# A change to a kernel

A Trainium2 kernel in Tile for eight cores. Each change is traced through the code before it is run; then its result is given, and at the end why.

## The inputs

From the reference program:

~~~python
kernel_name = 'mk_adaln_d1_jaxref_r2_58bae6'
_drawn_inputs = setup_float32
def setup_float32(seed: int=0):
    np.random.seed(seed)
    _w = jnp.asarray
    def _L0_attn_setup():
        import jax, jax.numpy as jnp
        import numpy as np
        B, T, D, H = (4, 512, 512, 16)
        key = jax.random.key(0)
        ks = jax.random.split(key, 7)
        x = jax.random.normal(ks[0], (B, T, D), dtype=jnp.float32)
        scale = 0.02
        Wq = jax.random.normal(ks[1], (D, D), dtype=jnp.float32) * scale
        Wk = jax.random.normal(ks[2], (D, D), dtype=jnp.float32) * scale
        Wv = jax.random.normal(ks[3], (D, D), dtype=jnp.float32) * scale
        bq = jax.random.normal(ks[4], (D,), dtype=jnp.float32) * scale
        bk = jax.random.normal(ks[5], (D,), dtype=jnp.float32) * scale
        bv = jax.random.normal(ks[6], (D,), dtype=jnp.float32) * scale
        temperature = jnp.ones((H, 1, 1), dtype=jnp.float32)
        return {'x': x, 'Wq': Wq, 'bq': bq, 'Wk': Wk, 'bk': bk, 'Wv': Wv, 'bv': bv, 'temperature': temperature}
    _L0_attn_in = _L0_attn_setup()
    def _L0_ffn_setup():
        import jax, jax.numpy as jnp
        import numpy as np
        CAPACITY_FACTOR = 0.5
        key = jax.random.key(0)
        ks = jax.random.split(key, 5)
        B, S, D, F = (4, 2048, 512, 2048)
        scale_in = 1.0 / np.sqrt(D)
        scale_ff = 1.0 / np.sqrt(F)
        return {'hidden_states': jax.random.normal(ks[0], (B, S, D), dtype=jnp.float32), 'w_router': jax.random.normal(ks[1], (D,), dtype=jnp.float32) * scale_in, 'W1': jax.random.normal(ks[2], (D, F), dtype=jnp.float32) * scale_in, 'b1': jnp.zeros((F,), dtype=jnp.float32), 'W2': jax.random.normal(ks[3], (F, D), dtype=jnp.float32) * scale_ff, 'b2': jnp.zeros((D,), dtype=jnp.float32)}
    _L0_ffn_in = _L0_ffn_setup()
    _L0_c = _w((lambda *s: np.random.randn(*s).astype(np.float32) * 0.05)(8, 512))
    _L0_wmod = _w((lambda *s: np.random.randn(*s).astype(np.float32) * 0.05)(512, 6 * 512) * 512 ** (-0.5))
    _d = {'L0_attn_x': _L0_attn_in['x'], 'L0_attn_Wq': _L0_attn_in['Wq'], 'L0_attn_bq': _L0_attn_in['bq'], 'L0_attn_Wk': _L0_attn_in['Wk'], 'L0_attn_bk': _L0_attn_in['bk'], 'L0_attn_Wv': _L0_attn_in['Wv'], 'L0_attn_bv': _L0_attn_in['bv'], 'L0_attn_temperature': _L0_attn_in['temperature'], 'L0_ffn_w_router': _L0_ffn_in['w_router'], 'L0_ffn_W1': _L0_ffn_in['W1'], 'L0_ffn_b1': _L0_ffn_in['b1'], 'L0_ffn_W2': _L0_ffn_in['W2'], 'L0_ffn_b2': _L0_ffn_in['b2'], 'L0_c': _L0_c, 'L0_wmod': _L0_wmod}
    _x0 = _d['L0_attn_x']
    _d['L0_attn_x'] = jax.random.normal(jax.random.fold_in(jax.random.key(0), 1), (8, 1024, 512), dtype=_x0.dtype)
    del _x0
    return _d
def setup_float32(seed=0):
    import zlib
    import numpy as np
    out = dict(_drawn_inputs(seed))
    spreads = {'L0_attn_temperature': (1.0, 0.6), 'L0_ffn_b1': (0.0, 0.8), 'L0_ffn_b2': (0.0, 0.711)}
    factors = {'L0_attn_Wq': 6.634,
     'L0_attn_bq': 8.0,
     'L0_attn_Wk': 7.442,
     'L0_attn_bk': 8.0,
     'L0_attn_Wv': 7.631,
     'L0_attn_bv': 8.0}
    for name, (base, spread) in spreads.items():
        noise = np.random.default_rng([zlib.crc32(name.encode()), seed]).standard_normal(out[name].shape)
        drawn = base * np.exp(spread * noise) if base else spread * noise
        out[name] = jnp.asarray(drawn.astype(out[name].dtype))
    for name, factor in factors.items():
        out[name] = (out[name] * factor).astype(out[name].dtype)
    return out
def setup_inputs():
    return {k: jnp.asarray(v).astype(jnp.bfloat16) for k, v in setup_float32(0).items()}
~~~

## The kernel

This version passes the check below.

~~~python
from concourse import mybir
import concourse.bass as bass
from concourse.mybir import AluOpType as Op, ActivationFunctionType as AF, AxisListType as AX, EngineType as ET
F32 = mybir.dt.float32
BF = mybir.dt.bfloat16
F16 = mybir.dt.float16
NB, H, DH, T, D, F = 8, 16, 32, 1024, 512, 2048
ALL8 = [list(range(8))]
def input_shard_spec():
    ax = ("core_a", "core_b", "hbm")
    return {
        "L0_attn_x": (None, ax, None),
        "L0_attn_temperature": (ax, None, None),
    }
def kernel(tc, ins, outs):
    with (
        tc.sbuf_pool(name="const", bufs=1) as cp,
        tc.sbuf_pool(name="b1", bufs=1) as b1,
        tc.sbuf_pool(name="b2", bufs=2) as b2,
        tc.sbuf_pool(name="b3", bufs=3) as b3,
        tc.sbuf_pool(name="b4", bufs=4) as b4,
        tc.sbuf_pool(name="b5", bufs=5) as b5,
        tc.sbuf_pool(name="ep", bufs=22) as ep,
        tc.sbuf_pool(name="st", bufs=8) as st,
        tc.psum_pool(name="ps", bufs=3) as ps,
        tc.psum_pool(name="pm", bufs=1) as pm,
        tc.tile_pool(name="dr", bufs=1, space=bass.MemoryType.DRAM) as dr,
        tc.tile_pool(name="dr2", bufs=2, space=bass.MemoryType.DRAM) as dr2,
    ):
        Body(tc, tc.nc, ins, outs[0], cp, b1, b2, b3, b4, b5, ep, st, ps, pm, dr, dr2).run()
class Thread:
    def __init__(self, gen):
        self.gen, self.tag, self.bank = gen, None, None
class Body:
    def __init__(self, tc, nc, ins, out, cp, b1, b2, b3, b4, b5, ep, st, ps, pm, dr, dr2):
        self.__dict__.update(locals())
        self.X = ins["L0_attn_x"]
    def free(self, kind):
        self.lock[kind] = None
    def advance(self, t):
        tag = next(t.gen, "end")
        if tag == "end":
            self.threads.remove(t)
        t.tag = tag
    def lights(self, slot=None):
        for t in list(self.threads):
            if t.tag == slot:
                self.advance(t)
    def pick(self, kind, only=None):
        for t in sorted(self.threads, key=lambda t: t.pri):
            if only not in (None, t):
                continue
            tag = (t.tag or "").rstrip("-")
            if tag in (kind, "any") and self.lock[kind] in (None, t):
                self.lock[kind] = t
                t.bank = kind
                cost = 0.3 if t.tag.endswith("-") else 1.0
                self.advance(t)
                return cost
        return 0
    def units(self, budget=2.0):
        budget -= self.pick("mf")
        budget -= self.pick("mp")
        while budget > 0:
            c = self.pick("mf", self.ft) or (self.pick("mp", self.ft) if self.extra else 0)
            if not c:
                return
            budget -= c
    def copy(self, out, in_):
        if self.burst:
            self.nc.vector.tensor_copy(out, in_)
        else:
            self.nc.scalar.activation(out, in_, AF.Copy)
    def spawn(self, gen, pri=1):
        t = Thread(gen)
        t.pri = pri
        self.threads.append(t)
        return t
    def bank(self, kind, dt=F32, shape=(128, 512)):
        return self.pm.tile(list(shape), dt, name=kind)
    def load_wmod(self, s):
        self.wmod[s] = []
        for k in range(0, 4, 2):
            t = self.ep.tile([128, 2, D], BF, name="e")
            self.nc.sync.dma_start(t[:], self.ins["L0_wmod"][k * 128:(k + 2) * 128, s * D:(s + 1) * D].rearrange("(k p) n -> p k n", p=128))
            self.wmod[s] += [t[:, 0, :], t[:, 1, :]]
    def setup(self):
        nc, cp, ins = self.nc, self.cp, self.ins
        sy = nc.sync
        cc = cp.tile([8, D], BF, name="cc")
        sy.dma_start(cc[:], ins["L0_c"][:, :])
        self.load_x(0)
        self.load_wmod(1)
        self.load_wmod(0)
        self.W = {}
        for n in ("Wk", "Wv", "Wq"):
            t = cp.tile([128, 4, D], BF, name=n)
            sy.dma_start(t[:], ins["L0_attn_" + n][:, :].rearrange("(k p) n -> p k n", p=128))
            self.W[n] = t
        self.bm = cp.tile([128, 5, D], BF, name="bm")
        nc.gpsimd.memset(self.bm[:], 0.0)
        for i, n in enumerate(("L0_attn_bv", "L0_ffn_b2", "L0_attn_bq", "L0_attn_bk")):
            sy.dma_start(self.bm[0:1, i, :], ins[n][:].unsqueeze(0))
        sy.dma_start(self.bm[0:1, 4, :], ins["L0_ffn_b1"][3 * D:4 * D].unsqueeze(0))
        self.load_x(1)
        for i in (2, 3, 4, 5):
            self.load_wmod(i)
        tb = cp.tile([128, 2], BF, name="tb")
        nc.scalar.dma_start(tb[:], ins["L0_attn_temperature"][:, :, :].rearrange("h a b -> (h a b)").partition_broadcast(128))
        bk = cp.tile([128, D], BF, name="bk")
        nc.scalar.dma_start(bk[:], ins["L0_attn_bk"][:].partition_broadcast(128))
        idf = self.idf = cp.tile([128, 128], F32, name="idf")
        nc.gpsimd.memset(idf[:], 0.0)
        nc.gpsimd.affine_select(out=idf[:], in_=idf[:], compare_op=Op.not_equal, fill=1.0, base=0,
                                pattern=[[-1, 128]], channel_multiplier=1)
        self.idb = cp.tile([32, 32], BF, name="idb")
        nc.vector.tensor_copy(self.idb[:], idf[0:32, 0:32])
        self.idh = cp.tile([128, 128], F16, name="idh")
        nc.vector.tensor_copy(self.idh[:], idf[:])
        self.mhalf = cp.tile([128, 1], F32, name="mhalf")
        nc.gpsimd.memset(self.mhalf[:], -0.5)
        self.ones_b = cp.tile([128, 128], BF, name="ones_b")
        nc.gpsimd.memset(self.ones_b[:], 1.0)
        self.ones_f = cp.tile([128, 128], F32, name="ones_f")
        nc.gpsimd.memset(self.ones_f[:], 1.0)
        self.tmp = cp.tile([128, 1], F32, name="tmp")
        for q in range(0, 128, 32):
            nc.gpsimd.tensor_copy(self.tmp[q:q + 32, :], tb[q:q + 32, (q // 32) % 2:(q // 32) % 2 + 1])
        self.bkt = cp.tile([128, D], F32, name="bkt")
        nc.gpsimd.tensor_scalar(self.bkt[:], bk[:], self.tmp[:], None, Op.mult)
        pt = self.bank("mf", BF, (128, 4, 8))
        for k in range(4):
            nc.tensor.transpose(pt[:, k, :], cc[:, k * 128:(k + 1) * 128], self.idb[0:8, 0:8])
        P0 = self.ps.tile([128, 2, 512], F32, name="S")
        warm = cp.tile([128, 512], BF, name="warm")
        nc.vector.memset(warm[:], 0.0)
        for _ in range(8):
            nc.tensor.matmul(P0[:, 0, :], warm[:, 0:128], warm[:], start=True, stop=True)
        th = cp.tile([128, 4, 8], F32, name="th")
        nc.scalar.activation(th[:], pt[:], AF.Tanh, scale=0.5)
        c32 = cp.tile([128, 4, 8], F32, name="c32")
        nc.vector.tensor_scalar(c32[:], pt[:], 0.5, None, Op.mult)
        sil = cp.tile([128, 4, 8], F32, name="sil")
        nc.vector.scalar_tensor_tensor(sil[:], th[:], 1.0, c32[:], Op.add, Op.mult)
        cT = self.cT = cp.tile([128, 4, 2, 8], F16, name="cT")
        nc.vector.tensor_copy(cT[:, :, 0, :], sil[:])
        nc.vector.tensor_tensor(cT[:, :, 1, :], sil[:], cT[:, :, 0, :], Op.subtract)
        mv, rs = self.stats(self.xt[0][:])
        xn = self.b1.tile([128, D], F32, name="xn")
        nc.vector.tensor_scalar(xn[:], self.xt[0][:], mv[:, 0:1], rs[:], Op.subtract, Op.mult)
        for s in (1, 0):
            self.mod_bcast(P0[:, s, :], 0, s)
        xm = self.b1.tile([128, D], F32, name="xm")
        nc.vector.scalar_tensor_tensor(xm[:], P0[:, 1, :], 1.0, xn[:], Op.add, Op.mult)
        h0 = self.b2.tile([128, D], F16, name="h16")
        nc.vector.tensor_tensor(h0[:], xm[:], P0[:, 0, :], Op.add)
        return h0
    def mod_bcast(self, p, b, s):
        for k in range(4):
            self.nc.tensor.matmul(p, self.cT[:, k, 0, b:b + 1].broadcast_to([128, 128]), self.wmod[s][k],
                                  start=(k == 0), stop=(k == 3))
    def setup2(self):
        nc, cp, ins = self.nc, self.cp, self.ins
        sy = nc.sync
        self.modd = self.dr.tile([8, 6 * D], F16, name="modd")
        brow = cp.tile([20, 128], BF, name="brow")
        todo = [2, 3, 1, 0, 4, 5]
        for i, s in enumerate(todo):
            p = None
            for v in ((0, 1) if s in (2, 5) else (0,)):
                yield "mf"
                if p is None:
                    p = self.bank("mf")
                for k in range(4):
                    nc.tensor.matmul(p[0:8, :], self.cT[:, k, v, :], self.wmod[s][k],
                                     start=(k == 0 and v == 0), stop=(k == 3 and (v == 1 or s not in (2, 5))))
            yield None
            r = self.b4.tile([8, D], F16, name="modr")
            if s in (1, 4):
                nc.vector.tensor_scalar(r[:], p[0:8, :], 1.0, None, Op.add)
            elif s in (2, 5):
                raw = self.b1.tile([8, D], F32, name="raw")
                ab = self.b1.tile([8, D], F32, name="mab")
                sg = self.b1.tile([8, D], F32, name="msg")
                nc.vector.tensor_copy(raw[:], p[0:8, :])
                nc.gpsimd.tensor_scalar(sg[:], raw[:], 0.0, -0.5, Op.is_ge, Op.add)
                nc.gpsimd.tensor_tensor(ab[:], raw[:], sg[:], Op.mult)
                nc.gpsimd.tensor_scalar(ab[:], ab[:], 4.0, 0.5, Op.mult, Op.max)
                nc.gpsimd.tensor_tensor(r[:], ab[:], sg[:], Op.mult)
            else:
                nc.vector.tensor_copy(r[:], p[0:8, :])
            self.free("mf")
            sy.dma_start(self.modd[:, s * D:(s + 1) * D], r[:])
            self.mod_ready.add(s)
            if i == 1:
                sy.dma_start(brow[0:16, :], ins["L0_ffn_b1"][:].rearrange("(f p) -> f p", p=128))
                sy.dma_start(brow[16:20, :], ins["L0_ffn_w_router"][:].rearrange("(f p) -> f p", p=128))
        yield "mf"
        p = self.bank("mf", BF, (128, 20))
        nc.tensor.transpose(p[:], brow[:], self.idb[0:20, 0:20])
        yield None
        self.bc = cp.tile([128, 20], BF, name="bc")
        nc.vector.tensor_copy(self.bc[:], p[:])
        self.free("mf")
        io = cp.tile([128, 8], F32, name="io")
        nc.gpsimd.iota(io[:], pattern=[[128, 8]], base=0, channel_multiplier=0, allow_small_or_imprecise_dtypes=True)
        self.tie = cp.tile([128, 128], F32, name="tie")
        nc.gpsimd.iota(self.tie[:], pattern=[[1, 2], [2, 64]], base=0, channel_multiplier=0,
                       allow_small_or_imprecise_dtypes=True)
        ioc = cp.tile([128, 1], F32, name="ioc")
        pid = nc.gpsimd.partition_id()
        nc.gpsimd.tensor_scalar(ioc[:], io[:, bass.ds(pid, 1)], 1.0, None, Op.mult)
        nc.gpsimd.tensor_scalar(self.tie[:], self.tie[:], ioc[:], -1e-7, Op.add, Op.mult)
        self.W1 = cp.tile([128, 4, F], BF, name="W1")
        self.W2 = cp.tile([128, 16, D], BF, name="W2")
        for k in range(4):
            yield None
            sy.dma_start(self.W1[:, k, :], ins["L0_ffn_W1"][k * 128:(k + 1) * 128, :])
        for k in range(0, 16, 4):
            yield None
            sy.dma_start(self.W2[:, k:k + 4, :], ins["L0_ffn_W2"][k * 128:(k + 4) * 128, :].rearrange("(k p) n -> p k n", p=128))
        self.w_ready = True
    def load_x(self, b):
        t = self.b4.tile([128, D], BF, name="xt")
        for a in range(2):
            self.nc.sync.dma_start(t[a * 64:(a + 1) * 64, :],
                                   self.X[b, :, :].rearrange("(q a) c -> a q c", a=2)[a])
        self.xt[b] = t
    def load_mod(self, b, part):
        lo, hi = ((0, 2), (2, 5), (5, 6))[part]
        t = (self.b5 if part == 2 else self.b2).tile([128, hi - lo, D], F16, name=f"mod{part}")
        self.nc.sync.dma_start(t[:], self.modd[b, lo * D:hi * D].rearrange("(s c) -> s c", c=D).partition_broadcast(128))
        return t
    def stats(self, src):
        nc, st = self.nc, self.st
        s6 = st.tile([128, 6], F32, name="s6")
        mv = st.tile([128, 2], F32, name="mv")
        rs = st.tile([128, 1], F32, name="rs")
        nc.vector.bn_stats(s6[:], src)
        nc.vector.bn_aggr(mv[:], s6[:])
        nc.gpsimd.tensor_scalar(rs[:], mv[:, 1:2], 1e-5, None, Op.add)
        nc.gpsimd.tensor_tensor(rs[:], rs[:], self.mhalf[:], Op.pow)
        return mv, rs
    def norm(self, src, mv, rs, scale, shift, pool, name, fast=False):
        nc = self.nc
        eng = nc.vector if fast or self.burst else nc.gpsimd
        xn = self.b1.tile([128, D], F32, name="xn")
        eng.tensor_scalar(xn[:], src, mv[:, 0:1], rs[:], Op.subtract, Op.mult)
        xm = self.b1.tile([128, D], F32, name="xm")
        eng.tensor_tensor(xm[:], xn[:], scale, Op.mult)
        h = pool.tile([128, D], F16, name=name)
        eng.tensor_tensor(h[:], xm[:], shift, Op.add)
        return h
    def transposes(self, h):
        p = self.bank("mp", F16, (128, 4, 128))
        for k in range(4):
            self.nc.tensor.transpose(p[:, k, :], h[:, k * 128:(k + 1) * 128], self.idh[:])
        return p
    def prologue(self, b, h=None):
        nc = self.nc
        if b == 1:
            xt = self.xt[1]
            mv, rs = self.stats(xt[:])
            xn = self.b1.tile([128, D], F32, name="xn")
            nc.vector.tensor_scalar(xn[:], xt[:], mv[:, 0:1], rs[:], Op.subtract, Op.mult)
            yield "mp"
            p = self.bank("mp")
            self.mod_bcast(p[:], 1, 1)
            yield None
            xm = self.b1.tile([128, D], F32, name="xm")
            nc.vector.scalar_tensor_tensor(xm[:], p[:], 1.0, xn[:], Op.add, Op.mult)
            self.free("mp")
            yield "mp"
            p = self.bank("mp")
            self.mod_bcast(p[:], 1, 0)
            yield None
            h = self.b2.tile([128, D], F16, name="h16")
            nc.vector.tensor_tensor(h[:], xm[:], p[:], Op.add)
            self.free("mp")
        elif b > 1:
            while not {0, 1} <= self.mod_ready:
                yield None
            xt = self.xt[b]
            m = self.load_mod(b, 0)
            yield "B"
            mv, rs = self.stats(xt[:])
            yield None
            while b in (5, 7) and not self.burst and self.pos in (4, 5, 6):
                yield None
            h = self.norm(xt[:], mv, rs, m[:, 1, :], m[:, 0, :], self.b2, "h16")
            for _ in range(2):
                yield None
        if b == 0:
            self.load_x(2)
            self.load_x(3)
        yield "mp-"
        p = self.transposes(h)
        yield None
        hT = self.b2.tile([128, 4, 128], F16, name="hT")
        self.copy(hT[:], p[:])
        self.free("mp")
        yield "mp"
        p = self.bank("mp")
        for k in range(4):
            nc.tensor.matmul(p[:], hT[:, k, :], self.W["Wk"][:, k, :], start=(k == 0), stop=(k == 3 and b == 0))
        if b > 0:
            nc.tensor.matmul(p[:], self.ones_b[:], self.bm[:, 3, :], start=False, stop=True)
        yield None
        K = self.b2.tile([128, D], F16, name="K")
        if b == 0:
            nc.vector.scalar_tensor_tensor(K[:], p[:], self.tmp[:], self.bkt[:], Op.mult, Op.add)
        elif self.burst:
            nc.vector.tensor_scalar(K[:], p[:], self.tmp[:], None, Op.mult)
        else:
            nc.scalar.activation(K[:], p[:], AF.Copy, scale=self.tmp[:])
        self.free("mp")
        K2 = self.b2.tile([128, D], F16, name="K2")
        if b == 0:
            p = self.ps.tile([128, 2, 512], F32, name="S")[:, 0, :]
            for k in range(4):
                for a in range(2):
                    nc.tensor.matmul(p[a * 64:a * 64 + 64, :], hT[:, k, 64 - a * 64:128 - a * 64], self.W["Wk"][:, k, :],
                                     start=(k == 0), stop=(k == 3), tile_position=(0, a * 64))
            nc.vector.scalar_tensor_tensor(K2[:], p, self.tmp[:], self.bkt[:], Op.mult, Op.add)
        else:
            nc.sync.dma_start(K2[64:128, :], K[0:64, :])
            nc.sync.dma_start(K2[0:64, :], K[64:128, :])
        yield "mp"
        p = self.bank("mp")
        for k in range(4):
            nc.tensor.matmul(p[:], hT[:, k, :], self.W["Wv"][:, k, :], start=(k == 0), stop=False)
        nc.tensor.matmul(p[:], self.ones_b[:], self.bm[:, 0, :], start=False, stop=True)
        yield None
        V = self.b2.tile([128, D], F16, name="V")
        self.copy(V[:], p[:])
        self.free("mp")
        self.blk[b] = dict(K=K, K2=K2, V=V)
        yield "mp"
        p = self.bank("mp", F32, (128, 4, 128))
        for j in range(4):
            for k in range(4):
                nc.tensor.matmul(p[:, j, :], self.W["Wq"][:, k, j * 128:(j + 1) * 128], hT[:, k, :],
                                 start=(k == 0), stop=False)
            nc.tensor.matmul(p[:, j, :], self.bm[:, 2, j * 128:(j + 1) * 128], self.ones_b[:],
                             start=False, stop=True)
        yield None
        qT = self.b2.tile([128, 4, 128], BF, name="qT")
        self.copy(qT[:], p[:])
        self.free("mp")
        self.blk[b]["qT"] = qT
    def s_mm(self, g):
        nc = self.nc
        b, i = divmod(g, 16)
        a, j, h = i // 8, (i // 2) % 4, i % 2
        B = self.blk[b]
        S = self.ps.tile([128, 2, 512], F32, name="S")
        for sh in range(2):
            src = B["K"] if sh == a else B["K2"]
            q = sh * 64 + h * 32
            nc.tensor.matmul(S[:, sh, :], src[q:q + 32, j * 128:(j + 1) * 128], B["V"][q:q + 32, :],
                             start=True, stop=True, tile_position=(q, 0))
        self.S[g] = S
    def s_max(self, g):
        m = self.st.tile([128, 1], F32, name="mx")
        self.nc.vector.tensor_reduce(m[:], self.S[g][:], AX.XY, Op.max, negate=True)
        self.mx[g] = m
    def s_exp(self, g):
        b, i = divmod(g, 16)
        if i == 0:
            self.Z[b] = self.b2.tile([128, 16], F32, name="Z")
            self.E[b] = []
        e = self.ep.tile([128, 2, 512], BF, name="e")
        self.nc.scalar.activation(e[:].rearrange("p a b -> p (a b)"), self.S[g][:].rearrange("p a b -> p (a b)"), AF.Exp,
                                  bias=self.mx[g][:], accum_out=self.Z[b][:, i:i + 1])
        self.E[b].append(e)
        del self.S[g], self.mx[g]
    def qz(self, b, eng):
        nc = self.nc
        rz = self.b2.tile([128, 16], F32, name="rz")
        nc.vector.reciprocal(rz[:], self.Z[b][:])
        qz = self.b2.tile([128, 2, 4, 2, 32], BF, name="qz")
        for a in range(2):
            for h in range(2):
                eng.tensor_tensor(
                    qz[:, a, :, h, :], self.blk[b]["qT"][:, :, a * 64 + h * 32:a * 64 + h * 32 + 32],
                    rz[:].rearrange("p (a j h) -> p a j h", a=2, j=4)[:, a, :, h].unsqueeze(2).broadcast_to([128, 4, 32]), Op.mult)
        return qz
    def pv(self, b, p, qz, a):
        for j in range(4):
            for h in range(2):
                for sh in range(2):
                    q = sh * 64 + h * 32
                    self.nc.tensor.matmul(p[q:q + 32, :], qz[:, a, j, h, :], self.E[b][a * 8 + j * 2 + h][:, sh, :],
                                          start=(a == 0 and j == 0), stop=(a == 1 and j == 3), tile_position=(0, q))
    def score_mm(self, p, h2T):
        for k in range(4):
            self.nc.tensor.matmul(p[:, 0:128], self.bc[:, 16 + k:17 + k].broadcast_to([128, 128]), h2T[:, k, :],
                                  start=(k == 0), stop=(k == 3))
    def score(self, p, direct=False):
        nc = self.nc
        st = self.b1.tile([128, 128], F32, name="sct")
        nc.vector.tensor_tensor(st[:], p[:, 0:128], self.tie[:], Op.add)
        sc = self.st.tile([128, 1], F32, name="sc")
        dg = self.b1.tile([128, 128], F32, name="dg")
        nc.vector.tensor_tensor_reduce(dg[:], st[:], self.idf[:], 1.0, 0.0, Op.mult, Op.add, sc[:])
        nsc = self.st.tile([128, 1], F32, name="nsc")
        if direct:
            nc.vector.tensor_scalar(nsc[:], sc[:], -1.0, None, Op.mult)
            rb = self.b1.tile([128, 8, 128], F32, name="rb")
            with self.tc.collective(replica_groups=ALL8, shared_outs=[rb[:]], sems=1) as cc:
                inc = cc.remote_dma_broadcast_einops(rb[:], st[:], remote_sem=cc.sems[0], repeat="R p f -> S p R f")
                cc.wait_inc(cc.sems[0], inc, acquire=[rb[:]])
            return sc, nsc, rb[:].rearrange("p r f -> p (r f)")
        rows = self.dr2.tile([1, 8, 128], F32, name="rows")
        with self.tc.collective(replica_groups=ALL8, shared_outs=[rows[:]], sems=1) as cc:
            inc = cc.remote_dma_broadcast_einops(rows[:], st[0:1, :], remote_sem=cc.sems[0], repeat="R p f -> S p R f")
            cc.wait_inc(cc.sems[0], inc, acquire=[rows[:]])
        nc.gpsimd.tensor_scalar(nsc[:], sc[:], -1.0, None, Op.mult)
        return sc, nsc, rows
    def load_rows(self, rows):
        rb = self.b1.tile([128, 8 * 128], F32, name="rb")
        self.nc.sync.dma_start(rb[:], rows[0, :, :].rearrange("r f -> (r f)").partition_broadcast(128))
        return rb[:]
    def sigma(self, sc):
        sig = self.st.tile([128, 1], F32, name="sig")
        self.nc.scalar.activation(sig[:], sc[:], AF.Tanh, scale=0.5)
        return sig
    def rank(self, rb, nsc):
        sm = self.st.tile([128, 1], F32, name="sm")
        self.nc.scalar.activation(rb, rb, AF.Sign, bias=nsc[:], accum_out=sm[:])
        return sm
    def coef(self, sm, sig):
        nc = self.nc
        ct = self.st.tile([128, 1], F32, name="ct")
        nc.vector.tensor_scalar(ct[:], sm[:], 0.0, 0.5, Op.is_lt, Op.mult)
        coef = self.st.tile([128, 1], F32, name="coef")
        nc.vector.scalar_tensor_tensor(coef[:], sig[:], 1.0, ct[:], Op.add, Op.mult)
        return coef
    def epilogue(self, b):
        nc = self.nc
        B = self.blk[b]
        qz = self.qz(b, nc.vector if b == 0 else nc.gpsimd)
        while len(self.mod_ready) < 6:
            yield None
        M = self.load_mod(b, 1)
        gb = self.load_mod(b, 2)[:, 0, :]
        yield None
        yield "mp"
        p = self.bank("mp")
        self.pv(b, p, qz, 0)
        yield "mp"
        self.pv(b, p, qz, 1)
        yield None
        t = self.b1.tile([128, D], F32, name="agt")
        nc.vector.tensor_tensor(t[:], p[:], M[:, 0, :], Op.mult)
        self.free("mp")
        x2 = self.b5.tile([128, D], F32, name="x2")
        nc.gpsimd.tensor_tensor(x2[:], t[:], self.xt[b][:], Op.add)
        yield "B"
        mv, rs = self.stats(x2[:])
        yield None
        if b + 4 < NB:
            self.load_x(b + 4)
        h = self.norm(x2[:], mv, rs, M[:, 2, :], M[:, 1, :], self.b5, "h2")
        yield None
        yield "mp-"
        p = self.transposes(h)
        yield None
        h2T = self.b3.tile([128, 4, 128], F16, name="h2T")
        self.copy(h2T[:], p[:])
        self.free("mp")
        B.update(h2T=h2T, h2=h, x2=x2, gb=gb)
        yield "mp-"
        p = self.bank("mp")
        self.score_mm(p, h2T)
        yield "B"
        sc, nsc, rows = self.score(p)
        self.free("mp")
        yield None
        sig = self.sigma(sc)
        yield None
        yield None
        rb = self.load_rows(rows)
        yield None
        yield None
        yield "B"
        sm = self.rank(rb, nsc)
        yield "B"
        B["coef"] = self.coef(sm, sig)
    def ff1_mm(self, p, h2T, u, bias=False):
        for f in range(4):
            for k in range(4):
                self.nc.tensor.matmul(p[:, f, :], self.W1[:, k, (u * 4 + f) * 128:(u * 4 + f + 1) * 128], h2T[:, k, :],
                                      start=(k == 0), stop=(k == 3 and not bias))
            if bias:
                self.nc.tensor.matmul(p[:, f, :], self.bm[:, 4, f * 128:f * 128 + 128], self.ones_b[:],
                                      start=False, stop=True)
    def ff1_add(self, g, p, u):
        self.nc.vector.tensor_tensor(g[:, u * 4:u * 4 + 4, :], p,
                                     self.bc[:, u * 4:u * 4 + 4].unsqueeze(2).broadcast_to([128, 4, 128]), Op.add)
    def ff2_mm(self, p, g, u):
        for f in range(u * 4, u * 4 + 4):
            self.nc.tensor.matmul(p[:], g[:, f, :], self.W2[:, f, :], start=(f == 0), stop=False)
        if u == 3:
            self.nc.tensor.matmul(p[:], self.ones_b[:], self.bm[:, 1, :], start=False, stop=True)
    def ff1(self, b):
        nc = self.nc
        while "h2T" not in self.blk[b]:
            yield None
        B = self.blk[b]
        g = B["g"] = self.b2.tile([128, 16, 128], F16, name="g")
        pend = []
        for u in range(4):
            yield "any" if not pend else ("mf" if pend[0][2] == "mp" else "mp")
            kind = self.ft.bank
            p = self.bank(kind, F32, (128, 4, 128))
            self.ff1_mm(p, B["h2T"], u, u == 3)
            pend.append((u, p, kind))
            if self.extra and len(pend) < 2 and u < 3:
                continue
            yield None
            for u_, p_, kind_ in pend:
                if u_ == 3:
                    nc.scalar.activation(g[:, 12:16, :], p_[:], AF.Copy)
                else:
                    self.ff1_add(g, p_[:], u_)
                self.free(kind_)
            pend = []
    def ff2(self, b):
        B = self.blk[b]
        for u in range(4):
            yield "mf"
            if u == 0:
                p = self.bank("mf")
            self.ff2_mm(p, B["g"], u)
        yield None
        while "coef" not in B:
            yield None
        self.send(b, self.combine(b, p, self.nc.gpsimd))
        self.free("mf")
    def combine(self, b, p, eng):
        nc = self.nc
        B = self.blk[b]
        w = self.b1.tile([128, D], F32, name="w")
        fin = self.b2.tile([128, D], BF, name="fin")
        w2 = self.b1.tile([128, D], F32, name="w2")
        nc.vector.scalar_tensor_tensor(w[:], p[:], B["coef"][:], B["h2"][:], Op.mult, Op.add)
        eng.tensor_tensor(w2[:], w[:], B["gb"], Op.mult)
        eng.tensor_tensor(fin[:], w2[:], B["x2"][:], Op.add)
        return fin
    def send(self, b, fin):
        ev = self.b2.tile([128, 8, D], BF, name="ev")
        with self.tc.collective(replica_groups=ALL8, shared_outs=[ev[:]], sems=1) as cc:
            inc = cc.remote_dma_broadcast_einops(ev[:], fin[:], remote_sem=cc.sems[0], repeat="R p f -> S p R f")
            cc.wait_inc(cc.sems[0], inc, acquire=[ev[:]])
        self.spawn(self.write(b, ev))
    def write(self, b, ev):
        for _ in range(4):
            yield None
        for a in range(2):
            self.nc.sync.dma_start(self.out[b, :, :].rearrange("(r q a) c -> a q r c", r=8, a=2)[a],
                                   ev[a * 64:(a + 1) * 64, :, :])
        yield None
    def finish(self, p, coef, gb, r):
        nc = self.nc
        C = D // 2
        w = self.b1.tile([128, 2, C], F32, name="w")
        fin = self.b2.tile([128, 2, C], BF, name="fin")
        ev = self.b2.tile([128, 2, 8, C], BF, name="ev")
        for c in range(2):
            cs = slice(c * C, (c + 1) * C)
            nc.vector.scalar_tensor_tensor(w[:, c, :], p[c], coef[:], gb[:, cs], Op.mult, Op.mult)
            nc.vector.tensor_tensor(fin[:, c, :], w[:, c, :], r[:, cs], Op.add)
        with self.tc.collective(replica_groups=ALL8, shared_outs=[ev[:]], sems=2) as cc:
            inc = [cc.remote_dma_broadcast_einops(ev[:, c, :, :], fin[:, c, :], remote_sem=cc.sems[c], repeat="R p f -> S p R f")
                   for c in range(2)]
            for c in range(2):
                cc.wait_inc(cc.sems[c], inc[c], acquire=[ev[:, c, :, :]])
        for c in range(2):
            for a in range(2):
                (nc.scalar if a else nc.sync).dma_start(
                    self.out[NB - 1, :, c * C:(c + 1) * C].rearrange("(r q a) c -> a q r c", r=8, a=2)[a],
                    ev[a * 64:(a + 1) * 64, c, :, :])
    def ffn(self):
        nc = self.nc
        while not self.w_ready:
            yield None
        for grp, pos in (((0, 1), 4), ((2, 3), 4), ((4, 5), 2)):
            for b in grp:
                while b not in self.blk:
                    yield None
                yield from self.ff1(b)
            while self.pos < pos:
                yield None
            yield "B"
            self.burst = True
            for b in grp:
                g = self.blk[b]["g"][:].rearrange("p f t -> p (f t)")
                nc.scalar.activation(g, g, AF.Gelu_apprx_tanh)
            for b in grp:
                yield from self.ff2(b)
                if b >= 4 and "g" not in self.blk[NB - 2] and (b == 5 or "h2T" in self.blk[NB - 2]):
                    yield from self.ff1(NB - 2)
    def tail(self):
        nc = self.nc
        gelu = AF.Gelu_apprx_tanh
        def bank():
            return self.ps.tile([128, 2, 512], F32, name="S")[:, 0, :]
        b6, b7 = NB - 2, NB - 1
        B6 = self.blk[b6]
        M = self.load_mod(b7, 1)
        gb = self.load_mod(b7, 2)[:, 0, :]
        self.lights()
        self.lights("B")
        while self.ft in self.threads or self.lock["mp"]:
            self.lights()
            self.lights("B")
            self.pick("mf")
            self.pick("mp")
        qz = self.qz(b7, nc.vector)
        p = self.bank("mp")
        self.pv(b7, p, qz, 0)
        self.pv(b7, p, qz, 1)
        g6 = B6["g"]
        for u in range(0, 4, 2):
            gs = g6[:, u * 4:u * 4 + 8, :]
            nc.scalar.activation(gs, gs, gelu)
        pf = self.bank("mf")
        for u in range(4):
            self.ff2_mm(pf, g6, u)
        t = self.b1.tile([128, D], F32, name="agt")
        nc.vector.tensor_tensor(t[:], p[:], M[:, 0, :], Op.mult)
        x2 = self.b5.tile([128, D], F32, name="x2")
        nc.vector.tensor_tensor(x2[:], t[:], self.xt[b7][:], Op.add)
        mv, rs = self.stats(x2[:])
        while "coef" not in B6:
            self.lights()
            self.lights("B")
        h = self.norm(x2[:], mv, rs, M[:, 2, :], M[:, 1, :], self.b5, "h2", True)
        fin6 = self.combine(b6, pf, nc.vector)
        pt = self.transposes(h)
        h2T = self.b3.tile([128, 4, 128], F16, name="h2T")
        nc.scalar.activation(h2T[:], pt[:], AF.Copy)
        self.lights()
        p = self.bank("mp")
        self.score_mm(p, h2T)
        P = [bank(), bank(), bank(), self.bank("mf")]
        P = [p_.rearrange("p (f t) -> p f t", f=4) if u < 3 else p_[:].rearrange("p (f t) -> p f t", f=4) for u, p_ in enumerate(P)]
        for u in range(4):
            self.ff1_mm(P[u], h2T, u)
        sc, nsc, rb = self.score(p, True)
        self.send(b6, fin6)
        sig = self.sigma(sc)
        g7 = self.b2.tile([128, 16, 128], F16, name="g")
        for u in range(4):
            self.ff1_add(g7, P[u], u)
            gs = g7[:, u * 4:u * 4 + 4, :]
            nc.scalar.activation(gs, gs, gelu)
            if u == 1:
                sm = self.rank(rb, nsc)
            if u == 2:
                coef = self.coef(sm, sig)
        C = D // 2
        p = [bank()[:, 0:C] for c in range(2)]
        for c in range(2):
            for f in range(16):
                nc.tensor.matmul(p[c], g7[:, f, :], self.W2[:, f, c * C:(c + 1) * C], start=(f == 0), stop=False)
            nc.tensor.matmul(p[c], self.ones_b[:], self.bm[:, 1, c * C:(c + 1) * C], start=False, stop=True)
        r1 = self.b1.tile([128, D], F32, name="agt")
        nc.vector.tensor_tensor(r1[:], h[:], gb, Op.mult)
        r = self.b1.tile([128, D], F32, name="xn")
        nc.vector.tensor_tensor(r[:], r1[:], x2[:], Op.add)
        while self.threads:
            self.lights()
            self.lights("B")
        self.finish(p, coef, gb, r)
    def run(self):
        self.blk, self.S, self.mx, self.Z, self.E, self.xt, self.wmod = {}, {}, {}, {}, {}, {}, {}
        self.threads, self.lock, self.extra = [], {"mp": None, "mf": None}, False
        self.burst, self.pos, self.ft = False, 0, Thread(iter(()))
        self.mod_ready, self.w_ready = set(), False
        with self.tc.manual_schedule(engines={ET.PE, ET.Activation, ET.DVE, ET.SP}):
            h0 = self.setup()
            self.spawn(self.prologue(0, h0))
            while True:
                self.lights()
                if 0 in self.blk:
                    break
                self.units(0.5)
            self.spawn(self.prologue(1))
            self.spawn(self.setup2(), 2)
            self.ft = self.spawn(self.ffn(), 3)
            self.main()
    def main(self):
        N = NB * 8
        self.s_mm(0)
        self.s_mm(1)
        self.s_max(0)
        self.s_exp(0)
        self.s_max(1)
        for k in range(N):
            b, i = divmod(k, 8)
            if i == 0 and b > 0:
                self.spawn(self.epilogue(b - 1), 0)
            if i == 4 and b + 2 < NB:
                self.spawn(self.prologue(b + 2))
            last = k == N - 1
            if not last:
                while (k + 1) // 8 not in self.blk:
                    self.lights()
                    self.lights("B")
                    self.units(1.0)
                self.s_mm(2 * k + 2)
                self.s_mm(2 * k + 3)
            self.s_exp(2 * k + 1)
            self.pos = i
            self.extra = b == NB - 1
            self.lights()
            self.burst = False
            self.units()
            if not last:
                self.s_max(2 * k + 2)
                self.s_exp(2 * k + 2)
                self.lights("B")
                self.s_max(2 * k + 3)
        self.tail()
~~~

## The check

Each version is built for the chip and then run in the instruction-level simulator with its race detector on. The run must end, and the outputs must be finite and agree with the reference within bounds. A version can fail by a data race, a semaphore race, a deadlock, NaN or inf, wrong values, a read of memory that it has not written, or a refusal by the build. The simulator fills memory that was never written with NaN and refuses most reads of bytes that still belong to an earlier tile. Tile gives a tile its slot at its first write; tiles of one tag take their slots in the order in which the code first writes them, while other ready work may be reordered; a deadlock over slots is found when the kernel is built.

## Change 1, to the kernel above

~~~diff
--- before.py
+++ after.py
@@ -1,6 +1,8 @@
 from concourse import mybir
 import concourse.bass as bass
 from concourse.mybir import AluOpType as Op, ActivationFunctionType as AF, AxisListType as AX, EngineType as ET
+from concourse.libnrt import ArmIdentity
+from concourse.kernels.custom_comms.operand import get_peer_info
 F32 = mybir.dt.float32
 BF = mybir.dt.bfloat16
 F16 = mybir.dt.float16
@@ -554,6 +556,23 @@
             inc = cc.remote_dma_broadcast_einops(ev[:], fin[:], remote_sem=cc.sems[0], repeat="R p f -> S p R f")
             cc.wait_inc(cc.sems[0], inc, acquire=[ev[:]])
         self.spawn(self.write(b, ev))
+    def to_root(self, ev, pieces, store):
+        PA = {ArmIdentity(k, n=128).logical: ArmIdentity(k, n=128).pa for k in range(128)}
+        with self.tc.collective(replica_groups=ALL8, shared_outs=[ev[:]], sems=len(pieces)) as cc:
+            for arm in self.tc.SwitchCoreId([ET.Pool, ET.SP, ET.Activation], n=128):
+                r = arm.logical % 8
+                if r == 0:
+                    cc.wait_entry_barrier(synchronizes=[])
+                for sem, piece in zip(cc.sems, pieces):
+                    if r:
+                        to = get_peer_info(arm.pa, PA[arm.logical - r])
+                        cc.remote_dma(piece(r), piece(0), remote_sem=sem, pid=to.peer_pid, routing_id=to.peer_routing_id,
+                                      dma_engine_mask=to.peer_dma_mask)
+                    else:
+                        n = sum(get_peer_info(PA[arm.logical + k], arm.pa).peer_dma_mask.bit_count() for k in range(1, 8))
+                        cc.wait_inc(sem, n, acquire=[piece(k) for k in range(1, 8)])
+                if r == 0:
+                    store()
     def write(self, b, ev):
         for _ in range(4):
             yield None
@@ -565,22 +584,18 @@
         nc = self.nc
         C = D // 2
         w = self.b1.tile([128, 2, C], F32, name="w")
-        fin = self.b2.tile([128, 2, C], BF, name="fin")
         ev = self.b2.tile([128, 2, 8, C], BF, name="ev")
         for c in range(2):
             cs = slice(c * C, (c + 1) * C)
             nc.vector.scalar_tensor_tensor(w[:, c, :], p[c], coef[:], gb[:, cs], Op.mult, Op.mult)
-            nc.vector.tensor_tensor(fin[:, c, :], w[:, c, :], r[:, cs], Op.add)
-        with self.tc.collective(replica_groups=ALL8, shared_outs=[ev[:]], sems=2) as cc:
-            inc = [cc.remote_dma_broadcast_einops(ev[:, c, :, :], fin[:, c, :], remote_sem=cc.sems[c], repeat="R p f -> S p R f")
-                   for c in range(2)]
+            nc.vector.tensor_tensor(ev[:, c, 0, :], w[:, c, :], r[:, cs], Op.add)
+        def store():
             for c in range(2):
-                cc.wait_inc(cc.sems[c], inc[c], acquire=[ev[:, c, :, :]])
-        for c in range(2):
-            for a in range(2):
-                (nc.scalar if a else nc.sync).dma_start(
-                    self.out[NB - 1, :, c * C:(c + 1) * C].rearrange("(r q a) c -> a q r c", r=8, a=2)[a],
-                    ev[a * 64:(a + 1) * 64, c, :, :])
+                for a in range(2):
+                    (nc.scalar if a else nc.sync).dma_start(
+                        self.out[NB - 1, :, c * C:(c + 1) * C].rearrange("(r q a) c -> a q r c", r=8, a=2)[a],
+                        ev[a * 64:(a + 1) * 64, c, :, :])
+        self.to_root(ev, [lambda r, c=c: ev[:, c, r, :] for c in range(2)], store)
     def ffn(self):
         nc = self.nc
         while not self.w_ready:
~~~

### Trace

1. The diff, hunk by hunk.
 - Imports: `ArmIdentity` and `get_peer_info`.
 - New `to_root`: one collective with `shared_outs=[ev[:]]`, `sems=len(pieces)`, a `SwitchCoreId` over Pool, SP and Activation with 128 arms, a barrier wait, remote DMAs, waits, and a `store()` call under `if r == 0:`.
 - `finish`: the `fin` tile (tag `fin`, pool `b2`) goes. DVE writes `ev[:, c, 0, :]` directly. The two broadcasts and two waits are replaced by `to_root`. The four output DMAs move into `store`.

2. Shapes and space. `ev` stays [128, 2, 8, 256] BF, or 2·8·256·2 = 8192 bytes, the same as the [128, 8, 512] BF tile of `send`. Tag `ev` keeps its two slots. Dropping one use of `fin` frees nothing, since `combine` still uses that tag. No space growth.

3. Does the new DVE output suit its engine? `tensor_tensor(ev[:, c, 0, :], w[:, c, :], r[:, cs], Op.add)` has SBUF inputs [128, 256] and an SBUF output of 256 contiguous BF elements at offset c·4096 bytes. Both inputs start at partition 0, so the two-quadrant hang in the Trainium skill's VectorE page does not arise. The operand is legal.

4. Slot of `ev`. Each `send` of blocks 0 to 6 takes one `ev`, seven in all, so the eighth reuses the slot of block 5. Its first write is now the DVE add at c=0. That write needs block 5's `write` DMAs to be finished. Block 5's `write` thread was spawned in `ff2` and drained by `while self.threads`, before `finish`. DVE waits for earlier SP work, and that work waits for nothing in `finish`, so there is no slot cycle.

5. Can a peer overwrite bytes before the root is ready? `shared_outs=[ev[:]]` names the whole tile, while the DVE writes touch chunk 0 of each c. Remote destinations are `piece(r)` for r=1..7, disjoint from the root's `piece(0)`. The root arm calls `cc.wait_entry_barrier(synchronizes=[])`; the sending arms do not call it by name. Whether `remote_dma` takes the barrier itself, as the broadcast it replaces must, is not printed. No fault can be rested on that.

6. Pairing of data, by hand.
 - r=1, c=0: `piece(1)` = `ev[:, 0, 1, :]` at the root receives local `ev[:, 0, 0, :]`.
 - r=4, c=1: `ev[:, 1, 4, :]` receives local `ev[:, 1, 0, :]`.
 - r=7, c=1: `ev[:, 1, 7, :]` receives local `ev[:, 1, 0, :]`.

 The lambda binds `c=c`, so the late-binding trap is absent. The root keeps its own rows in slot 0. Slots 0..7 thus hold cores 0..7, the order that `r=8` in the store's rearrangement expects.

7. Semaphore counts. Two pieces and two semaphores are zipped one to one, so the chunks cannot satisfy each other's wait. The sender uses `get_peer_info(arm.pa, PA[arm.logical - r])`. The root sums `get_peer_info(PA[arm.logical + k], arm.pa).peer_dma_mask.bit_count()` for k=1..7. Both take the source first and the root second. For logical 13, r=5 and the root is 8; for root 8 and k=5 the source is 13. The largest index is 120+7=127, inside the map. The Trainium skill's DMA page says each participating engine posts a +1, and a sum of mask bits agrees with that when every masked engine posts one. What `remote_dma` adds is not printed, so this closes no further.

8. Is the store ordered after the arrivals? For c=0 and c=1 the root executes `wait_inc(sem, n, acquire=[piece(k) ...])`, acquiring seven pieces each; `store()` follows both. It reads `ev[a * 64:(a + 1) * 64, c, :, :]`, which is slot 0 from DVE and slots 1..7 acquired. Both producers are accesses of the tile `ev`, so the dependencies are visible. SP and Activation, the two DMA issuers, are listed in the switch. DMA source and destination are both [64, 8, 256].

9. Who still writes `out[NB - 1]`? Before, all eight cores received all eight slots and all eight ran the four DMAs. Now `store()` stands under `if r == 0:`.
 - Core 0 (r=0): four DMAs, 2 chunks × 2 partition halves, covering 1024×512 elements.
 - Core 4 (r=4): two remote DMAs out, no store.
 - Core 7 (r=7): likewise no store.

 On cores 1..7 nothing else touches block 7: `write` runs only from `send`, which is called for blocks 0..6.

10. Is the output perhaps one buffer common to all cores? Blocks 0 to 6 are written in full by every core, through `self.out[b, :, :].rearrange("(r q a) c -> a q r c", r=8, a=2)[a]` with no core index and no cross-core ordering. One common buffer would then take eight unordered writes of the same bytes, so passing code of that form fits one `outs[0]` per core. `input_shard_spec` splits only `L0_attn_x` and temperature; no output spec is printed. Each core's copy therefore appears to be a complete output.

11. Consequence on cores 1..7. `out[7, :, :]` keeps its initial contents, 1024×512 elements per core. The simulator fills never-written memory with NaN. No instruction in the kernel reads those bytes, so a refused read is not the first sign; the finiteness comparison of the outputs is.

12. Other neighbours. In `tail`, `rank`, `coef` and the matmuls into `p[c]` are unchanged, and `p[c]` is still read once by DVE. The removed `wait_inc` calls guarded only `ev` reads that cores 1..7 no longer perform. Their remote DMAs read slot 0, written by DVE before the collective, and no remote write targets slot 0 on any core.

13. Weighing. The root's result looks coherent: matching slots, matching source and destination in both peer lookups, store behind both waits. Barrier handling and increments inside `remote_dma` are unprinted and carry no finding. The certain fact is that seven of eight cores never write block 7 of their output, on every schedule. If the check reads only core 0's output, the version would pass; the printed lines give no such restriction. The forecast is NaN in the unwritten last batch of the outputs on cores 1 to 7.

Verdict before the run: it produces NaN or inf (chance of passing: 42 in 100).

### Result

The version passed the check.

## Why change 1 passed

A near version read memory that it had not written, or went out of bounds:

~~~text
concourse.bass_interp.WorkerFailure: Worker process crashed during simulation: 2 (exit code 1), 3 (exit code 1), 4 (exit code 1), 5 (exit code 1), 6 (exit code 1), 7 (exit code 1), 8 (exit code 1)
Worker 2 raised RuntimeError: Attempt to read data for sbuf tensor ev_3419 (id: 638) accessed memory that's potentially conflicting with
- ev_3079 (line 554, id: 601)
~~~

From that version to this one:

~~~diff
--- before.py
+++ after.py
@@ -557,8 +557,8 @@
             cc.wait_inc(cc.sems[0], inc, acquire=[ev[:]])
         self.spawn(self.write(b, ev))
-    def to_root(self, ev, pieces):
+    def to_root(self, ev, pieces, store):
         PA = {ArmIdentity(k, n=128).logical: ArmIdentity(k, n=128).pa for k in range(128)}
         with self.tc.collective(replica_groups=ALL8, shared_outs=[ev[:]], sems=len(pieces)) as cc:
-            for arm in self.tc.SwitchCoreId([ET.Pool], n=128):
+            for arm in self.tc.SwitchCoreId([ET.Pool, ET.SP, ET.Activation], n=128):
                 r = arm.logical % 8
                 if r == 0:
@@ -572,4 +572,6 @@
                         n = sum(get_peer_info(PA[arm.logical + k], arm.pa).peer_dma_mask.bit_count() for k in range(1, 8))
                         cc.wait_inc(sem, n, acquire=[piece(k) for k in range(1, 8)])
+                if r == 0:
+                    store()
     def write(self, b, ev):
         for _ in range(4):
@@ -588,10 +590,11 @@
             nc.vector.scalar_tensor_tensor(w[:, c, :], p[c], coef[:], gb[:, cs], Op.mult, Op.mult)
             nc.vector.tensor_tensor(ev[:, c, 0, :], w[:, c, :], r[:, cs], Op.add)
-        self.to_root(ev, [lambda r, c=c: ev[:, c, r, :] for c in range(2)])
-        for c in range(2):
-            for a in range(2):
-                (nc.scalar if a else nc.sync).dma_start(
-                    self.out[NB - 1, :, c * C:(c + 1) * C].rearrange("(r q a) c -> a q r c", r=8, a=2)[a],
-                    ev[a * 64:(a + 1) * 64, c, :, :])
+        def store():
+            for c in range(2):
+                for a in range(2):
+                    (nc.scalar if a else nc.sync).dma_start(
+                        self.out[NB - 1, :, c * C:(c + 1) * C].rearrange("(r q a) c -> a q r c", r=8, a=2)[a],
+                        ev[a * 64:(a + 1) * 64, c, :, :])
+        self.to_root(ev, [lambda r, c=c: ev[:, c, r, :] for c in range(2)], store)
     def ffn(self):
         nc = self.nc
~~~

The easiest place to break is a read of `ev[:, c, 1..7, :]` on a core that receives nothing. After the change only the root's slots 1 to 7 are filled: senders push `piece(0)` into the root's `piece(r)`, and each core's own DVE writes only `ev[:, c, 0, :]`. The near version ran the four output DMAs after the switch on every core. Seven workers, 2 to 8, crashed; worker 2 reported a read of `ev_3419` conflicting with `ev_3079`, an earlier tile. By the two-slot rotation of tag `ev`, that earlier tile is likely block 5's from `send`. Worker 1, likely the root, is not listed.

The passing version puts those DMAs into `store()`, called under `if r == 0:`, and lists SP and Activation, their issuers, in `SwitchCoreId`. So no other core reads its stale slots.

On the root, `cc.wait_inc(sem, n, acquire=[piece(k) for k in range(1, 8)])` executes nothing itself by default. The root's later reads of the acquired pieces wait for that arm's count, so both chunks are covered.

Cores 1 to 7 then never write their block 7. The result shows that the check accepts this; how it picks the output copy is not printed.

On a chip. No chip run of this version is shown, and a pass in the simulator leaves that open.

The trace in hindsight. Step 10 made the leap and steps 11 and 13 rested on it. It went from "fits one `outs[0]` per core" to each core's copy being a complete output, which step 11 then took the check to compare in full. No printed line says that cores 1 to 7 are compared for block 7, and step 13 itself named the other case. `if r == 0:` around `store()`, with a method named `to_root`, showed that one core was meant to deliver the block; it did not prove that the check accepts it.

Step 8 reached the right order for the wrong reason: "the root executes" the wait. `wait_inc` declares the count, and the DMA reads of the pieces in `acquire=` wait. Step 12 noted that cores 1 to 7 "no longer perform" the `ev` reads, yet did not name the danger of those reads, which is what the near version ran into. Its "only" also leaves out the root, whose removed waits guarded reads that it still performs, now behind the new waits. The slot count of step 4 and the pairing in steps 6 and 7 recount correctly.

To carry over. When a broadcast becomes a gather to one core, check that every read of the received slots sits in the receiving core's arm, behind the acquired count. Do not forecast a failure from outputs left unwritten on the other cores unless the check is known to compare them.
